# LSTM cell state moved into the idle PSUM gate bank, with the carry copy moved later in the step and a new wait before the next chunk's inputs

A Trainium2 kernel in raw Bass, reviewed for correctness before it was run.

## The reference

~~~python
import numpy as np
import jax
import jax.numpy as jnp
def _softmax(x, axis=-1):
    return jax.nn.softmax(x, axis=axis)
def _gelu(x):
    return jax.nn.gelu(x, approximate=True)
def _silu(x):
    return jax.nn.silu(x)
def _sigmoid(x):
    return jax.nn.sigmoid(x)
def _layernorm(x, axis=-1, eps=1e-05):
    m = jnp.mean(x, axis=axis, keepdims=True)
    v = jnp.var(x, axis=axis, keepdims=True)
    return (x - m) / jnp.sqrt(v + eps)
def _scatter_add(tgt, idx, src, axis=0):
    return tgt.at[idx].add(src)
def _segment_sum(src, seg, n):
    return jax.ops.segment_sum(src, seg, n)
kernel_name = 'mk_adaln_attn_ffn_d1_seqx_r8_1b65b6'
def setup_inputs(seed: int=0):
    np.random.seed(seed)
    _w = jnp.asarray
    def _rec_inputs():
        import jax
        import jax.numpy as jnp
        _rk = jax.random.key(seed)
        x = -5.13e-06 + 0.01765 * jax.random.normal(jax.random.fold_in(_rk, 1), (4, 256, 128), jnp.float32)
        _lenS = 256 - jax.random.randint(jax.random.fold_in(_rk, 7), (4,), 0, max(1, 256 // 4) + 1, jnp.int32)
        _lenS2 = 256 - jax.random.randint(jax.random.fold_in(_rk, 8), (4,), 0, max(1, 256 // 4) + 1, jnp.int32)
        cond_1024 = 0.0061147 + 1.02565 * jax.random.normal(jax.random.fold_in(_rk, 11), (4, 128), jnp.float32)
        return (x, cond_1024)
    x, cond_1024 = _rec_inputs()
    def _L0_cond_setup():
        import math
        import jax, jax.numpy as jnp
        import numpy as np
        EPS = 1e-07
        MAX_TANH_ARG = 1.0 - 1e-05
        def _norm(x):
            return jnp.sqrt(jnp.sum(x * x, axis=-1, keepdims=True)).clip(EPS)
        def logmap0(x):
            n = _norm(x)
            return jnp.arctanh(jnp.clip(n, EPS, MAX_TANH_ARG)) * x / n
        def expmap0(v):
            n = _norm(v)
            return jnp.tanh(n) * v / n
        def mobius_add(x, y):
            x2 = jnp.sum(x * x, -1, keepdims=True)
            y2 = jnp.sum(y * y, -1, keepdims=True)
            xy = jnp.sum(x * y, -1, keepdims=True)
            num = (1 + 2 * xy + y2) * x + (1 - x2) * y
            den = (1 + 2 * xy + x2 * y2).clip(EPS)
            return num / den
        def plin(x, w, b):
            return expmap0(logmap0(x) @ w + b)
        def layer_norm(x, eps=1e-06):
            m = x.mean(-1, keepdims=True)
            v = ((x - m) ** 2).mean(-1, keepdims=True)
            return (x - m) / jnp.sqrt(v + eps)
        def _beta(a, b):
            return math.exp(math.lgamma(a) + math.lgamma(b) - math.lgamma(a + b))
        D, H, FF = (128, 16, 512)
        HD = D // H
        BETA_N = _beta(D / 2, 0.5)
        BETA_H = _beta(HD / 2, 0.5)
        def _to_heads(p):
            B, S, _ = p.shape
            t = logmap0(p).reshape(B, S, H, HD) * (BETA_H / BETA_N)
            return expmap0(jnp.transpose(t, (0, 2, 1, 3)))
        def _from_heads(ph):
            B, _, S, _ = ph.shape
            t = logmap0(ph) * (BETA_N / BETA_H)
            t = jnp.transpose(t, (0, 2, 1, 3)).reshape(B, S, D)
            return expmap0(t)
        key = jax.random.key(seed)
        ks = jax.random.split(key, 20)
        B, S = (4, 128)
        x = expmap0(0.02 * jax.random.normal(ks[0], (B, S, D), jnp.float32))
        t_emb = jax.random.normal(ks[1], (B, 1, D), jnp.float32)
        g = lambda k, sh: 0.02 * jax.random.normal(k, sh, jnp.float32)
        return {'x': x, 't_emb': t_emb, 'w_q': g(ks[2], (D, D)), 'b_q': jnp.zeros((D,), jnp.float32), 'w_k': g(ks[3], (D, D)), 'b_k': jnp.zeros((D,), jnp.float32), 'w_v': g(ks[4], (D, D)), 'b_v': jnp.zeros((D,), jnp.float32), 'w_o': g(ks[5], (D, D)), 'b_o': jnp.zeros((D,), jnp.float32), 'w_f1': g(ks[6], (D, FF)), 'b_f1': jnp.zeros((FF,), jnp.float32), 'w_f2': g(ks[7], (FF, D)), 'b_f2': jnp.zeros((D,), jnp.float32), 'w_ada': g(ks[8], (D, 6 * D)), 'b_ada': jnp.zeros((6 * D,), jnp.float32)}
    _L0_cond_all = _L0_cond_setup()
    _L0_cond_in = {k: v for k, v in _L0_cond_all.items() if k in ('w_q', 'b_q', 'w_k', 'b_k', 'w_v', 'b_v', 'w_o', 'b_o', 'w_f1', 'b_f1', 'w_f2', 'b_f2', 'w_ada', 'b_ada')}
    del _L0_cond_all
    def _L0_attn_setup():
        import math
        import jax, jax.numpy as jnp
        import numpy as np
        D_MODEL = 128
        N_HEADS = 16
        D_K = D_MODEL // N_HEADS
        D_C = 32
        B, S = (2, 256)
        key = jax.random.key(seed)
        ks = jax.random.split(key, 7)
        sd = lambda fan_in: 1.0 / math.sqrt(fan_in)
        return {'x': jax.random.normal(ks[0], (B, S, D_MODEL), dtype=jnp.float32), 'W_dq': jax.random.uniform(ks[1], (D_MODEL, D_C), minval=-sd(D_MODEL), maxval=sd(D_MODEL), dtype=jnp.float32), 'W_uq': jax.random.uniform(ks[2], (D_C, N_HEADS * D_K), minval=-sd(D_C), maxval=sd(D_C), dtype=jnp.float32), 'W_dkv': jax.random.uniform(ks[3], (D_MODEL, D_C), minval=-sd(D_MODEL), maxval=sd(D_MODEL), dtype=jnp.float32), 'W_uk': jax.random.uniform(ks[4], (D_C, N_HEADS * D_K), minval=-sd(D_C), maxval=sd(D_C), dtype=jnp.float32), 'W_uv': jax.random.uniform(ks[5], (D_C, N_HEADS * D_K), minval=-sd(D_C), maxval=sd(D_C), dtype=jnp.float32), 'W_o': jax.random.uniform(ks[6], (N_HEADS * D_K, D_MODEL), minval=-sd(N_HEADS * D_K), maxval=sd(N_HEADS * D_K), dtype=jnp.float32)}
    _L0_attn_all = _L0_attn_setup()
    _L0_attn_in = {k: v for k, v in _L0_attn_all.items() if k in ('W_dq', 'W_uq', 'W_dkv', 'W_uk', 'W_uv', 'W_o')}
    del _L0_attn_all
    def _L0_cond2_setup():
        import jax, jax.numpy as jnp
        import numpy as np
        import math
        N, T, D, H = (64, 64, 128, 128)
        key = jax.random.key(seed)
        k1, k2, k3, k4 = jax.random.split(key, 4)
        x = jax.random.normal(k1, (N, T, D), dtype=jnp.float32)
        h0 = jax.random.normal(k2, (N, H), dtype=jnp.float32)
        Wx = jax.random.normal(k3, (D, 4 * H), dtype=jnp.float32) / math.sqrt(D)
        Wh = jax.random.normal(k4, (H, 4 * H), dtype=jnp.float32) / math.sqrt(H)
        b = jnp.zeros((4 * H,), dtype=jnp.float32)
        return {'x': x, 'h0': h0, 'Wx': Wx, 'Wh': Wh, 'b': b}
    _L0_cond2_all = _L0_cond2_setup()
    _L0_cond2_in = {k: v for k, v in _L0_cond2_all.items() if k in ('Wx', 'Wh', 'b')}
    del _L0_cond2_all
    def _L0_ffn_setup():
        import jax, jax.numpy as jnp
        import numpy as np
        N_EMBD = 128
        N_STATE = 512
        key = jax.random.key(seed)
        k_x, k_w1, k_b1, k_w2, k_b2 = jax.random.split(key, 5)
        x = jax.random.normal(k_x, (4, 256, N_EMBD), dtype=jnp.float32)
        w1 = jax.random.normal(k_w1, (N_EMBD, N_STATE), dtype=jnp.float32) * (1.0 / np.sqrt(N_EMBD))
        b1 = jax.random.normal(k_b1, (N_STATE,), dtype=jnp.float32) * 0.02
        w2 = jax.random.normal(k_w2, (N_STATE, N_EMBD), dtype=jnp.float32) * (1.0 / np.sqrt(N_STATE))
        b2 = jax.random.normal(k_b2, (N_EMBD,), dtype=jnp.float32) * 0.02
        return {'x': x, 'w1': w1, 'b1': b1, 'w2': w2, 'b2': b2}
    _L0_ffn_all = _L0_ffn_setup()
    _L0_ffn_in = {k: v for k, v in _L0_ffn_all.items() if k in ('w1', 'b1', 'w2', 'b2')}
    del _L0_ffn_all
    return {'x': x, 'cond_1024': cond_1024, 'L0_cond_w_q': _L0_cond_in['w_q'], 'L0_cond_b_q': _L0_cond_in['b_q'], 'L0_cond_w_k': _L0_cond_in['w_k'], 'L0_cond_b_k': _L0_cond_in['b_k'], 'L0_cond_w_v': _L0_cond_in['w_v'], 'L0_cond_b_v': _L0_cond_in['b_v'], 'L0_cond_w_o': _L0_cond_in['w_o'], 'L0_cond_b_o': _L0_cond_in['b_o'], 'L0_cond_w_f1': _L0_cond_in['w_f1'], 'L0_cond_b_f1': _L0_cond_in['b_f1'], 'L0_cond_w_f2': _L0_cond_in['w_f2'], 'L0_cond_b_f2': _L0_cond_in['b_f2'], 'L0_cond_w_ada': _L0_cond_in['w_ada'], 'L0_cond_b_ada': _L0_cond_in['b_ada'], 'L0_attn_W_dq': _L0_attn_in['W_dq'], 'L0_attn_W_uq': _L0_attn_in['W_uq'], 'L0_attn_W_dkv': _L0_attn_in['W_dkv'], 'L0_attn_W_uk': _L0_attn_in['W_uk'], 'L0_attn_W_uv': _L0_attn_in['W_uv'], 'L0_attn_W_o': _L0_attn_in['W_o'], 'L0_cond2_Wx': _L0_cond2_in['Wx'], 'L0_cond2_Wh': _L0_cond2_in['Wh'], 'L0_cond2_b': _L0_cond2_in['b'], 'L0_ffn_w1': _L0_ffn_in['w1'], 'L0_ffn_b1': _L0_ffn_in['b1'], 'L0_ffn_w2': _L0_ffn_in['w2'], 'L0_ffn_b2': _L0_ffn_in['b2']}
def reference(x, cond_1024, L0_cond_w_q, L0_cond_b_q, L0_cond_w_k, L0_cond_b_k, L0_cond_w_v, L0_cond_b_v, L0_cond_w_o, L0_cond_b_o, L0_cond_w_f1, L0_cond_b_f1, L0_cond_w_f2, L0_cond_b_f2, L0_cond_w_ada, L0_cond_b_ada, L0_attn_W_dq, L0_attn_W_uq, L0_attn_W_dkv, L0_attn_W_uk, L0_attn_W_uv, L0_attn_W_o, L0_cond2_Wx, L0_cond2_Wh, L0_cond2_b, L0_ffn_w1, L0_ffn_b1, L0_ffn_w2, L0_ffn_b2):
    import jax
    import jax.numpy as jnp
    def _L0_cond_ref(x, t_emb, w_q, b_q, w_k, b_k, w_v, b_v, w_o, b_o, w_f1, b_f1, w_f2, b_f2, w_ada, b_ada):
        import math
        import jax, jax.numpy as jnp
        import numpy as np
        EPS = 1e-07
        MAX_TANH_ARG = 1.0 - 1e-05
        def _norm(x):
            return jnp.sqrt(jnp.sum(x * x, axis=-1, keepdims=True)).clip(EPS)
        def logmap0(x):
            n = _norm(x)
            return jnp.arctanh(jnp.clip(n, EPS, MAX_TANH_ARG)) * x / n
        def expmap0(v):
            n = _norm(v)
            return jnp.tanh(n) * v / n
        def mobius_add(x, y):
            x2 = jnp.sum(x * x, -1, keepdims=True)
            y2 = jnp.sum(y * y, -1, keepdims=True)
            xy = jnp.sum(x * y, -1, keepdims=True)
            num = (1 + 2 * xy + y2) * x + (1 - x2) * y
            den = (1 + 2 * xy + x2 * y2).clip(EPS)
            return num / den
        def plin(x, w, b):
            return expmap0(logmap0(x) @ w + b)
        def layer_norm(x, eps=1e-06):
            m = x.mean(-1, keepdims=True)
            v = ((x - m) ** 2).mean(-1, keepdims=True)
            return (x - m) / jnp.sqrt(v + eps)
        def _beta(a, b):
            return math.exp(math.lgamma(a) + math.lgamma(b) - math.lgamma(a + b))
        D, H, FF = (128, 16, 512)
        HD = D // H
        BETA_N = _beta(D / 2, 0.5)
        BETA_H = _beta(HD / 2, 0.5)
        def _to_heads(p):
            B, S, _ = p.shape
            t = logmap0(p).reshape(B, S, H, HD) * (BETA_H / BETA_N)
            return expmap0(jnp.transpose(t, (0, 2, 1, 3)))
        def _from_heads(ph):
            B, _, S, _ = ph.shape
            t = logmap0(ph) * (BETA_N / BETA_H)
            t = jnp.transpose(t, (0, 2, 1, 3)).reshape(B, S, D)
            return expmap0(t)
        ada = t_emb @ w_ada + b_ada
        sh_msa, sc_msa, g_msa, sh_mlp, sc_mlp, g_mlp = jnp.split(ada, 6, axis=-1)
        residual = x
        xn = layer_norm(logmap0(x))
        xm = expmap0(xn * (1 + sc_msa) + sh_msa)
        q = _to_heads(plin(xm, w_q, b_q))
        k = _to_heads(plin(xm, w_k, b_k))
        v = _to_heads(plin(xm, w_v, b_v))
        qt, kt, vt = (logmap0(q), logmap0(k), logmap0(v))
        scores = jnp.einsum('bhqd,bhkd->bhqk', qt, kt) / math.sqrt(HD)
        attn = jax.nn.softmax(scores, axis=-1)
        out_h = expmap0(jnp.einsum('bhqk,bhkd->bhqd', attn, vt))
        attn_out = plin(_from_heads(out_h), w_o, b_o)
        attn_t = g_msa * logmap0(attn_out)
        x = mobius_add(residual, expmap0(attn_t))
        residual = x
        xn = layer_norm(logmap0(x))
        xm = expmap0(xn * (1 + sc_mlp) + sh_mlp)
        ff = plin(plin(xm, w_f1, b_f1), w_f2, b_f2)
        ff_t = g_mlp * logmap0(ff)
        return mobius_add(residual, expmap0(ff_t))
    def _L0_attn_ref(x, W_dq, W_uq, W_dkv, W_uk, W_uv, W_o):
        import math
        import jax, jax.numpy as jnp
        import numpy as np
        D_MODEL = 128
        N_HEADS = 16
        D_K = D_MODEL // N_HEADS
        D_C = 32
        B, S = (2, 256)
        Bx, Sx, _ = x.shape
        c_q = x @ W_dq
        Q = (c_q @ W_uq).reshape(Bx, Sx, N_HEADS, D_K)
        c_kv = x @ W_dkv
        K = (c_kv @ W_uk).reshape(Bx, Sx, N_HEADS, D_K)
        V = (c_kv @ W_uv).reshape(Bx, Sx, N_HEADS, D_K)
        scores = jnp.einsum('bqhd,bkhd->bhqk', Q, K) / math.sqrt(D_K)
        causal = jnp.tril(jnp.ones((Sx, Sx), dtype=bool))
        scores = jnp.where(causal, scores, -jnp.inf)
        attn = jax.nn.softmax(scores, axis=-1)
        out = jnp.einsum('bhqk,bkhd->bqhd', attn, V).reshape(Bx, Sx, N_HEADS * D_K)
        return out @ W_o
    def _L0_cond2_ref(x, h0, Wx, Wh, b):
        import jax, jax.numpy as jnp
        import numpy as np
        import math
        N, T, D, H = (64, 64, 128, 128)
        Hdim = h0.shape[1]
        xW = jnp.einsum('ntd,dg->ntg', x, Wx) + b
        def step(carry, xw_t):
            prev_h, prev_c = carry
            a = xw_t + prev_h @ Wh
            i = jax.nn.sigmoid(a[:, :Hdim])
            f = jax.nn.sigmoid(a[:, Hdim:2 * Hdim])
            o = jax.nn.sigmoid(a[:, 2 * Hdim:3 * Hdim])
            g = jnp.tanh(a[:, 3 * Hdim:])
            next_c = f * prev_c + i * g
            next_h = o * jnp.tanh(next_c)
            return ((next_h, next_c), next_h)
        c0 = jnp.zeros_like(h0)
        _, hs = jax.lax.scan(step, (h0, c0), jnp.swapaxes(xW, 0, 1))
        return jnp.swapaxes(hs, 0, 1)
    def _L0_ffn_ref(x, w1, b1, w2, b2):
        import jax, jax.numpy as jnp
        import numpy as np
        N_EMBD = 128
        N_STATE = 512
        h = jax.nn.gelu(jnp.einsum('bse,eh->bsh', x, w1) + b1, approximate=False)
        return jnp.einsum('bsh,he->bse', h, w2) + b2
    x = x + _L0_attn_ref(_L0_cond_ref(x, cond_1024[:, None, :], L0_cond_w_q, L0_cond_b_q, L0_cond_w_k, L0_cond_b_k, L0_cond_w_v, L0_cond_b_v, L0_cond_w_o, L0_cond_b_o, L0_cond_w_f1, L0_cond_b_f1, L0_cond_w_f2, L0_cond_b_f2, L0_cond_w_ada, L0_cond_b_ada), L0_attn_W_dq, L0_attn_W_uq, L0_attn_W_dkv, L0_attn_W_uk, L0_attn_W_uv, L0_attn_W_o)
    x = x + _L0_ffn_ref(_L0_cond2_ref(x, cond_1024, L0_cond2_Wx, L0_cond2_Wh, L0_cond2_b), L0_ffn_w1, L0_ffn_b1, L0_ffn_w2, L0_ffn_b2)
    return x
_drawn_inputs = setup_inputs
def setup_inputs(seed=0):
    import zlib
    import numpy as np
    out = dict(_drawn_inputs(seed))
    spreads = {'L0_cond_b_q': (0.0, 2.0),
     'L0_cond_b_k': (0.0, 2.0),
     'L0_cond_b_v': (0.0, 0.312),
     'L0_cond_b_o': (0.0, 0.1),
     'L0_cond_b_f1': (0.0, 0.1),
     'L0_cond_b_f2': (0.0, 0.1),
     'L0_cond_b_ada': (0.0, 0.1),
     'L0_cond2_b': (0.0, 0.1)}
    factors = {'L0_cond_w_q': 43.429,
     'L0_cond_w_k': 8.0,
     'L0_cond_w_v': 6.6,
     'L0_attn_W_dq': 64.0,
     'L0_attn_W_uq': 64.0,
     'L0_attn_W_uk': 64.0}
    for name, (base, spread) in spreads.items():
        noise = np.random.default_rng([zlib.crc32(name.encode()), seed]).standard_normal(out[name].shape)
        drawn = base * np.exp(spread * noise) if base else spread * noise
        out[name] = jnp.asarray(drawn.astype(out[name].dtype))
    for name, factor in factors.items():
        out[name] = (out[name] * factor).astype(out[name].dtype)
    return out
~~~

## The kernel before

This version passed the check below.

Parts that the change does not touch are left out, as marked.

~~~python
import math
from contextlib import ExitStack
import concourse.bass as bass
from concourse import mybir
ALU = mybir.AluOpType
ACT = mybir.ActivationFunctionType
AX = mybir.AxisListType
F32 = mybir.dt.float32
F16 = mybir.dt.float16
BF16 = mybir.dt.bfloat16
I32 = mybir.dt.int32
B, S, D, H = 4, 256, 128, 16
HD = D // H
FF = 512
P = 128
HALVES = S // P
TILES = B * HALVES
GROUP = 4
NG = H // GROUP
FC = FF // P
VP = 32
SIDE = TILES // 2
LN_EXP = "natural_log_exp_and_others"
TANH_EXP = "exp_and_others"
GELU = "gelu_and_others"
EPS = 1e-7
MAX_TANH_ARG = 1.0 - 1e-5
CLIP = math.atanh(0.9999899864196777)
LN_EPS = 1e-6
TINY = EPS * EPS
SERIES_TO = 0.25
def _beta(a, b):
    return math.exp(math.lgamma(a) + math.lgamma(b) - math.lgamma(a + b))
HEADS_UP = _beta(HD / 2, 0.5) / _beta(D / 2, 0.5)
SCALE = 1.0 / math.sqrt(HD)
MASKED = -1e30
QK_SCALE = 1024.0
SLOTS = 4
ROOT_BITS = float(0x5F1FFFF9)
ROOT_S = 0.375
ROOT_K = 0.703952253 * ROOT_S
ROOT_C = ROOT_K * 2.38924456
LN2 = math.log(2.0)
LN_BITS = LN2 / 2 ** 23
LN_FROM = -(127.0 - 0.0450466) * LN2
(X_SQ, ARG, IS_SMALL, LN_MINUS, LN_PLUS, N_SQ, ALPHA, V_FACTOR, ROOT, NEWTON, GUARDED) = range(11)
FRONT_COLS = 11
(A_IN, A_MOD, NORM_SQ, NORM_MOD, Y, Y_MOD, T1, T1_MOD, T2, T2_MOD, FACT, Y_FACTOR, XY, U_NORM, TANH_N, Y_SQ, X_WEIGHT,
 U_WEIGHT, DENOM, XSQ, RATIO, R_SQ, SMALL, SERIES, QUOT, LOG, EXPD, MEAN_SQ) = range(28)
SIDE_COLS = 28
STEPS = 32
CHUNKS = S // STEPS
GW = 4 * B
H_SCALE = 4096.0
W_SCALE = 16.0
A_SCALE = H_SCALE * W_SCALE
C_SCALE = 2.0 ** -9
C_LEAST = 2.0 ** -63
C_LEAST_BITS = 0x20000000
CW = 6
BF16_PARTS = 3
BIAS_ROWS = BF16_PARTS * 4
VW = HD + 1
def adaln_attention_lstm_ffn(nc, x, cond, w_q, b_q, w_k, b_k, w_v, b_v, w_o, b_o, w_f1, b_f1, w_f2, b_f2,
                             w_ada, b_ada, W_dq, W_uq, W_dkv, W_uk, W_uv, W_o, Wx, Wh, b_g, w1, b1, w2, b2, out):
    with ExitStack() as ctx:
        def sb(name, shape, dt=F32):
            return ctx.enter_context(nc.sbuf_tensor(name, shape, dt))
        def ps(name, shape, dt=F32):
            return ctx.enter_context(nc.psum_tensor(name, shape, dt))
        def sem(name):
            return ctx.enter_context(nc.semaphore(name))
# ... lines 73 to 148 left out
        bf1_rows = ada_b[:, 0:FF]
        coT = sb("coT", [P, 2, B, STEPS])
        qz = sb("qz", [P, 2, B, GROUP, STEPS])
        kT = sb("kT", [P, B, S])
        vbd = sb("vbd", [P, B, CHUNKS, H, VW])
# ... lines 154 to 158 left out
        bg_parts = p_mla[0:1].rearrange("p a n -> p (a n)").bitcast(BF16)[:, 0:BIAS_ROWS * D].rearrange("p (r n) -> p r n", n=D)
        gates = hn[:].rearrange("p a t h -> p (a t h)")[:, 0:6 * B * CW].rearrange("p (k a b s) -> p k a b s", k=2, a=3, b=B)
        cell_out = small[:, 0:2 * CW * B // TILES, :].rearrange("p k t -> p (k t)").rearrange("p (k b s) -> p k b s", k=2, b=B)
        cell_in1, cell_in0, gate_o = gates[:, :, 0], gates[:, :, 1], gates[:, :, 2, :, 0]
        gates_out = [bass.AP(hn, 3 * k * B * CW + 3, [[3 * TILES * H, P], [(B - 1) * CW + 4, 2], [B * CW - 1, 2], [CW, B]]) for k in range(2)]
        h_fac = sb("h_fac", [P, 2, B, 3])
        h0 = sb("h0", [P, B])
        h_parts = vaug[:].rearrange("p t h v -> p (t h v)").bitcast(F16)[:, 0:2 * S * B * 3].rearrange("p (a t b s) -> p a t b s", a=2, t=S, b=B)
# ... lines 167 to 256 left out
        coT_ready = sem("coT_ready")
        mqk_mm = sem("mqk_mm")
        mqk_ready = sem("mqk_ready")
        mv_mm = sem("mv_mm")
        mv_ready = sem("mv_ready")
        ms_mm = sem("ms_mm")
        mx_ready = sem("mx_ready")
        mp_ready = sem("mp_ready")
        mt_ready = sem("mt_ready")
        mpv_mm = sem("mpv_mm")
        mr_ready = sem("mr_ready")
        mo_normed = sem("mo_normed")
        mo_turned = sem("mo_turned")
        moT_ready = sem("moT_ready")
        h_ready = sem("h_ready")
        hb_ready = sem("hb_ready")
        h_consts = sem("h_consts")
        w1_ready = sem("w1_ready")
        gates_mm = sem("gates_mm")
        gates_act = sem("gates_act")
        cell_consts = sem("cell_consts")
        c_new = sem("c_new")
        o_ready = sem("o_ready")
        c_kept = sem("c_kept")
        c_inverse = sem("c_inverse")
        th_act = sem("th_act")
        ff_mm = sem("ff_mm")
        gel_ready = sem("gel_ready")
        y_mm = sem("y_mm")
        ld_b2 = sem("ld_b2")
        x_biased = sem("x_biased")
        y_ready = sem("y_ready")
        stored = [sem("stored_even"), sem("stored_odd")]
        block = ctx.enter_context(nc.Block())
        qk_f = q_tm[:].rearrange("p a t h d -> p (a t h) d")
        def doubled(a):
            return a.unsqueeze(2).to_broadcast([P, TILES * H, 2, HD])
        x_tiles = x.rearrange("b (h p) d -> p (b h) d", p=P)
        x_steps = x.rearrange("b (c t) d -> b t c d", t=STEPS)
        out_steps = out.rearrange("b (c t) d -> c t b d", t=STEPS)
        def row(a):
            return a.rearrange("(a n) -> a n", a=1)
        def spread(a, n=P):
            return row(a).partition_broadcast(n).rearrange("p a n -> p (a n)")
        def column(a, c):
            return a.rearrange("(c p) -> p c", c=c)
        UNITS = [(k, g, bp, jp) for k in range(HALVES) for g in range(NG) for bp in range(2) for jp in range(2)]
        PER_GROUP = 4
        PER_HALF = NG * PER_GROUP
        EVEN, ODD = (6, 0), (7, 1)
        def unit_count(c):
            return NG if c < 4 else 2 * NG
        def unit_base(c):
            return sum(unit_count(i) for i in range(c))
        def unit_of(c, u):
            if c == 0:
                return u, (0, 1, 2, 3), (3, 4, 0, 1)[u], u
            if c < 4:
                return u, (0, 1, 2, 3), 3 + u % 2, u % 2
            gp, bp, odd = u // 4, u // 2 % 2, u % 2
            return 2 * gp + odd, (2 * bp, 2 * bp + 1), (3, 0)[bp] + odd, 2 * bp + odd
        def bank_free(c, u):
            m = unit_base(c) + u
            if c == 0:
                return 0
            if c < 4 or (c == 4 and u < 2):
                return m - 1
            return m - 3 if c > 4 or u >= 4 else 0
# ... lines 325 to 329 left out
        PLAN = {
# ... lines 331 to 357 left out
        FFN_STEPS = [198, 203, 208, 224, 229, 234, 239, 248]
        FEED = dict(up=(0, 1, 2, 3), gelu=(4, 5), wo=4, down=(5, 6, 7, 8), result=9)
        FEED_LATE = dict(up=(0, 0, 1, 1), gelu=(2, 3), wo=2, down=(3, 4, 5, 6), result=7)
        VEC_GAP = "000101111100111010011101100001111000000000000000000000110000000100110000010"
        VEC_REST = "233343440402113030041334322004012020000000002222222000440023222000432023333"
        ACT_REST = "000000000000000100100000000120000000003000123030300000000000120012000100000"
        PE_REST = "000000000000000000000000000000000000100012121212003312222300000000000000000"
        SOON = 8
        INPUTS_AT = {STEPS - 5: (0, 1), STEPS - 4: (1, 3), STEPS - 3: (3, 5), STEPS - 2: (5, 7), STEPS - 1: (7, 9)}
# ... lines 367 to 370 left out
        BIASED = [199, 200, 201, 202, 203, 204, 205, 206]
        PIECES = [(c, 0, P) for c in range(CHUNKS - 1)] + [(CHUNKS - 1, 0, P - VP), (CHUNKS - 1, P - VP, P)]
        LAST = len(PIECES) - 1
# ... lines 374 to 433 left out
        def _(pool):
# ... lines 435 to 461 left out
            for i in range(BF16_PARTS):
                nc.gpsimd.affine_select(out=gate_cols[:], in_=gate_cols[:], compare_op=ALU.not_equal, fill=1.0, base=-4 * i,
                                        pattern=[[0, STEPS], [-1, 4], [0, B]], channel_multiplier=1).then_inc(masks, 1)
                pool.wait_ge(masks, 13 + i)
            pool.wait_ge(w_ready, 6)
# ... lines 467 to 480 left out
            pool.wait_ge(pv_mm, len(UNITS) // 2)
            nc.gpsimd.memset(cell_in1[:, :, :, 0:2], C_SCALE).then_inc(cell_consts, 1)
            nc.gpsimd.memset(cell_in1[:, :, :, 2:6:3], 0.0).then_inc(cell_consts, 1)
            nc.gpsimd.memset(cell_in1[:, :, :, 4], 0.5).then_inc(cell_consts, 1)
            nc.gpsimd.memset(cell_in0[:, :, :, 0], 0.0).then_inc(cell_consts, 1)
            nc.gpsimd.memset(cell_in0[:, :, :, 4], 0.5).then_inc(cell_consts, 1)
            nc.gpsimd.memset(cell_in0[:, 0, :, 3], 1.0 / C_LEAST).then_inc(cell_consts, 1)
            nc.gpsimd.memset(cell_in0[:, 0, :, 5], C_LEAST).then_inc(cell_consts, 1)
            nc.gpsimd.memset(h_off[:, :, :, 0], -1.0).then_inc(h_consts, 1)
            nc.gpsimd.memset(h_off[:, :, :, 1], 0.0).then_inc(h_consts, 1)
        @block.scalar
        def _(act):
# ... lines 493 to 497 left out
            def root(a, y):
# ... lines 499 to 502 left out
                act.wait_ge(act_ch, taken[1])
                nc.scalar.activation(y, y, ACT.Exp, scale=-0.5).then_inc(roots_out, 1)
            def squared(src):
                for k in range(2):
# ... lines 507 to 513 left out
            nc.scalar.activation(col(LN_PLUS), col(ARG), ACT.Ln, bias=1.0)
            nc.scalar.activation(col(LN_MINUS), col(ARG), ACT.Ln, bias=1.0, scale=-1.0).then_inc(ln_ready, 1)
            root(col(ARG), col(ROOT))
            squared(v_tm)
# ... lines 518 to 551 left out
            def exps(first, last):
                for w in range(first, last):
# ... lines 554 to 556 left out
                    nc.scalar.activation(p_cond[w % 6], bank[:, 2 * (w % 2):2 * (w % 2) + 2, :].rearrange("p k n -> p (k n)"),
                                         ACT.Exp, scale=SCALE / QK_SCALE ** 2).then_inc(exp_done, 1)
            def o_copy(g):
                act.wait_ge(pv_mm, 2 * (NG + g + 1))
                nc.scalar.activation(oTs[:, 2 + g, :].rearrange("p (s b) -> p b s", b=B),
                                     bank[:, 4, :].rearrange("p (b s) -> p b s", b=B), ACT.Copy).then_inc(o_copied, 1)
            def side(k):
# ... lines 564 to 573 left out
                def bent(n):
                    act.wait_ge(tanh_in, 2 * k + n + 1)
                    nc.scalar.activation(sm[:, k, TANH_N, :], sm[:, k, U_NORM, :], ACT.Tanh).then_inc(tanh_out, 1)
                act.wait_ge(oT_mm, k + 1)
                for i in range(2):
# ... lines 579 to 589 left out
                for n in range(2):
                    act.wait_ge(log_in, 2 * k + n + 1)
                    nc.scalar.activation(sm[:, k, EXPD, :], sm[:, k, LOG, :], ACT.Exp, scale=-1.0).then_inc(log_out, 1)
                    yield ("log1", "log2")[n]
                yield from sums(2, v_k, NORM_SQ)
# ... lines 595 to 661 left out
            def m_exp(c, u, part):
                m = unit_base(c) + u
                g, bs, at, _ = unit_of(c, u)
                n = STEPS * (c + 1)
                act.wait_ge(mx_ready, m + 1)
                if m >= 2:
# ... lines 668 to 672 left out
            def attend(c, i):
# ... lines 674 to 678 left out
                for part in range(2):
                    if i == at["qz"][part]:
# ... lines 681 to 683 left out
                        for j in (2 * part, 2 * part + 1):
                            nc.scalar.activation(qz[:, c % 2, :, j, :], bank[:, 2, P:2 * P].rearrange("p (b t) -> p b t", b=B), ACT.Copy,
                                                 scale=head_col[:, j:j + 1])
                if i == at["kt"]:
                    nc.scalar.activation(kT[:, :, STEPS * c:STEPS * c + STEPS], bank[:, 2, 2 * P:3 * P].rearrange("p (b t) -> p b t", b=B),
                                         ACT.Copy).then_inc(mqk_ready, 1)
                for j, i0 in enumerate(at["ex"]):
                    if i == i0:
                        m_exp(c, j // 2, j % 2)
                if i == at["ot"]:
                    act.wait_ge(mo_turned, c + 1)
                    nc.scalar.activation(oT[:, P * c:P * c + P].rearrange("p (t b) -> p b t", b=B),
                                         bank[:, 5, 2 * P:3 * P].rearrange("p (b t) -> p b t", b=B), ACT.Copy).then_inc(moT_ready, 1)
            for i in range(PLAN[0]["ot"] + 1):
                attend(0, i)
                if i == 8:
                    until(second, "second")
            until(second, "bent")
            def gelu(p, fs=range(FC)):
                c, a, z = PIECES[p]
                if fs[0] == 0:
                    act.wait_ge(ff_mm, p + 1)
                    if 2 <= p < LAST:
                        act.wait_ge(y_mm, p - 1)
                for f in fs:
                    nc.scalar.activation(gel[:, c % 2, f, a:z], bank[:, c % 2, f * P + a:f * P + z], ACT.Gelu,
                                         scale=1.0 / A_SCALE, bias=b1s[:, f:f + 1]).then_inc(gel_ready, 1)
            for t in range(S):
                k = t % 2
                src = bank[:, 6 + (t // STEPS) % 2, (t % STEPS) * GW:(t % STEPS + 1) * GW]
                act.wait_ge(gates_mm, t + 1)
                nc.scalar.activation(gates_out[k], src.rearrange("p (u v b) -> p u v b", u=2, v=2), ACT.Tanh, scale=1.0 / A_SCALE).then_inc(gates_act, 1)
                act.wait_ge(c_new, t + 1)
                nc.scalar.activation(h_fac[:, k, :, 1], cell_out[:, k, :, 5], ACT.Tanh, scale=1.0 / C_SCALE).then_inc(th_act, 1)
                for c in attending(t):
                    attend(c, t)
                if t == FFN_STEPS[0]:
                    nc.scalar.preload_act_table_set(GELU)
                go_on(second, ACT_REST, t)
                for p, i, feed in feeding(t):
                    for j in range(2):
                        if i == feed["gelu"][j]:
                            gelu(p, range(2 * j, 2 * j + 2))
            gelu(LAST)
        @block.vector
        def _(vec):
            counts = {}
            def go(ins, signal=None):
                s = dve if signal is None else signal
                ins.then_inc(s, 1)
                counts[id(s)] = counts.get(id(s), 0) + 1
                return s
            def done(s=dve):
                vec.wait_ge(s, counts[id(s)])
            def step(ins, signal=None):
                done(go(ins, signal))
            V = nc.vector
            def wide(a):
                return a.unsqueeze(2).to_broadcast([P, SIDE, D])
            def col(k):
                return small[:, k, :]
            vec.wait_ge(consts, 2)
            go(V.tensor_reduce(head_rows[:], ident[:].rearrange("p (j n) -> p j n", j=GROUP), AX.X, ALU.add))
            go(V.tensor_reduce(head_col[:], ident[:].rearrange("p (g j e) -> p j g e", g=NG, j=GROUP), AX.XY, ALU.add))
            done()
            go(V.tensor_copy(head_full[:].rearrange("p (g j d) -> p g j d", g=NG, j=GROUP),
                             head_rows[:].unsqueeze(1).unsqueeze(3).to_broadcast([P, NG, GROUP, HD])))
            go(V.tensor_scalar(head_col[:], head_col[:], SCALE, None, ALU.mult))
            vec.wait_ge(ld_x, 16)
            for t in range(TILES):
# ... lines 754 to 768 left out
            step(V.scalar_tensor_tensor(col(X_SQ), var, float(D), col(ARG), ALU.mult, ALU.add))
            step(V.tensor_scalar(col(ARG), col(X_SQ), TINY, None, ALU.max), roots_in)
            vec.wait_ge(cond_t, 1)
            go(V.tensor_copy(condT[:], bank[:, 0, 0:B]), cond_ready)
            go(V.tensor_copy(condR[:], bank[:, 0, 0:B].unsqueeze(2).to_broadcast([P, B, P])), cond_ready)
            go(V.tensor_copy(condS[:], bank[:, 0, 0:B].unsqueeze(1).to_broadcast([P, STEPS, B])), cond_ready)
            rsqrt(col(ARG), col(ROOT), col(NEWTON))
            step(V.tensor_tensor(col(ARG), col(ARG), col(ROOT), ALU.mult))
            step(V.tensor_scalar(col(ARG), col(ARG), MAX_TANH_ARG, None, ALU.min), ratio_ready)
            step(V.tensor_tensor(col(N_SQ), col(ARG), col(ARG), ALU.mult))
            go(V.tensor_scalar(col(IS_SMALL), col(ARG), SERIES_TO, None, ALU.is_lt))
            step(V.tensor_scalar(col(ALPHA), col(N_SQ), 1.0 / 13, None, ALU.mult))
            for k in (11, 9, 7, 5, 3):
                step(V.scalar_tensor_tensor(col(ALPHA), col(ALPHA), 1.0 / k, col(N_SQ), ALU.add, ALU.mult))
# ... lines 783 to 789 left out
            step(V.tensor_tensor(col(ARG), col(ARG), var, ALU.mult))
            step(V.tensor_scalar(col(ARG), col(ARG), LN_EPS, None, ALU.add), roots_in)
            vec.wait_ge(ld_adab, 16)
            go(V.tensor_scalar(ada_b[:, D:2 * D], ada_b[:, D:2 * D], 1.0, None, ALU.add))
            go(V.tensor_scalar(ada_b[:, 4 * D:5 * D], ada_b[:, 4 * D:5 * D], 1.0, None, ALU.add))
            done()
            for i in range(2):
# ... lines 797 to 804 left out
            for t in range(TILES):
                go(V.scalar_tensor_tensor(v_tm[:, t, :], ta[:, t, :], small[:, ARG, t:t + 1], ada[:, t // HALVES, 0, :], ALU.mult, ALU.add),
                   sq_in if t % 4 == 3 else None)
            vec.wait_ge(ada_mm, 3)
            go(V.tensor_tensor(adaR[:].rearrange("p s d -> p (s d)"), bank[:, 3, :], ada_b[:, 2 * D:6 * D], ALU.add), adaR_ready)
# ... lines 810 to 812 left out
            done()
            step(V.tensor_scalar(col(GUARDED), col(V_FACTOR), TINY, None, ALU.max), roots_in)
            rsqrt(col(GUARDED), col(V_FACTOR), col(NEWTON))
            step(V.tensor_scalar(col(V_FACTOR), col(V_FACTOR), CLIP, 1.0, ALU.mult, ALU.min))
# ... lines 817 to 832 left out
            step(V.tensor_reduce(nq[:, 0, :], hn_f, AX.X, ALU.add))
            go(V.tensor_scalar(hn_x, hn_g, TINY, None, ALU.max), roots_in)
            go(V.tensor_scalar(nq[:, 1, :], nq[:, 0, :], TINY, None, ALU.max), roots_in)
            rsqrt(hn_x, hn_g, hn_t, 1)
            rsqrt(nq[:, 1, :], nq[:, 0, :], nq[:, 2, :])
# ... lines 838 to 865 left out
            def side(k):
# ... lines 867 to 875 left out
                def root(a, y, wide=1):
                    def at(name):
                        return sm[:, k, name:name + wide, :].rearrange("p a n -> p (a n)")
                    done(late)
                    on(V.tensor_scalar(at(y).bitcast(I32), at(a).bitcast(I32), -0.5, ROOT_BITS, ALU.mult, ALU.add))
                    yield
                    done(late)
# ... lines 883 to 1074 left out
                done(late)
                on(V.tensor_scalar(at(A_IN), at(A_IN), LN_EPS, None, ALU.add))
                yield
                for i in range(SIDE):
# ... lines 1079 to 1103 left out
                else:
                    for f in range(FC):
# ... lines 1106 to 1110 left out
                        if f:
                            done(late)
                            for i in range(2):
                                ns = slice(256 * i, 256 * i + 256)
                                ins = V.tensor_tensor(f1q[:, 0, ns], f1q[:, 0, ns], f1q[:, f, ns], ALU.add)
                                go(ins, f1_sq) if f == FC - 1 and i else on(ins)
                                yield
                vec.wait_ge(f1_norm, k + 1)
                on(V.tensor_scalar(at(A_IN), bank[:, base[0], 0:SIDE] if k else at(NORM_SQ), TINY, None, ALU.max))
                yield
                yield from root(A_IN, FACT)
# ... lines 1122 to 1151 left out
            until(first, "end")
            go(V.memset(h_fac[:], 0.0))
            until(second, "first")
            def m_max(c, u):
                m = unit_base(c) + u
                g, bs, at, _ = unit_of(c, u)
                n = STEPS * (c + 1)
                vec.wait_ge(ms_mm, m + 1)
                if m >= 2:
# ... lines 1161 to 1163 left out
            def m_turn(c, u, part):
                m = unit_base(c) + u
                g, bs, _, to = unit_of(c, u)
                n = STEPS * (c + 1) * len(bs) // 2
                vec.wait_ge(mp_ready, 2 * m + part + 1)
                if NG * c + g >= 2:
                    vec.wait_ge(mpv_mm, NG * c + g - 1)
                V.transpose(pt_mla[:, to, n * part:n * (part + 1)], p_mla[:, m % 2, n * part:n * (part + 1)]).then_inc(mt_ready, 1)
            def attend(c, i):
                at = PLAN[c]
                for part in range(2):
                    if i == at["vb"][part]:
                        bs = slice(2 * part, 2 * part + 2)
                        vec.wait_ge(mv_mm, c + 2 if c else part + 1)
                        V.tensor_tensor(vbd[:, bs, c, :, 0:HD],
                                        bank[:, 7 if c == 0 and part == 0 else 2, 256 * part:256 * part + 256].rearrange("p (b h d) -> p b h d", b=2, d=HD),
                                        head_full[:].rearrange("p (h d) -> p h d", d=HD).unsqueeze(1).to_broadcast([P, 2, H, HD]),
                                        ALU.mult).then_inc(mv_ready, 1)
# ... lines 1182 to 1187 left out
                if i == at["nm"]:
                    vec.wait_ge(mpv_mm, NG * (c + 1))
                    if c:
                        vec.wait_ge(mo_turned, c)
                    tr = bank[:, 5, 0:H * VW].rearrange("p (h v) -> p h v", v=VW)
                    go(V.reciprocal(rdm[:], tr[:, :, HD]), mr_ready)
                    done(mr_ready)
                    V.tensor_tensor(mo[:], tr[:, :, 0:HD], rdm[:].unsqueeze(2).to_broadcast([P, H, HD]), ALU.mult).then_inc(mo_normed, 1)
            vec.wait_ge(cell_consts, 7)
            vec.wait_ge(h_consts, 2)
            attend(0, PLAN[0]["vb"][0])
            for q in range(2):
                for u in (2 * q, 2 * q + 1):
                    m_max(0, u)
                if q:
                    attend(0, PLAN[0]["vb"][1])
                for u in (2 * q, 2 * q + 1):
                    for part in range(2):
                        m_turn(0, u, part)
            attend(0, PLAN[0]["nm"])
            until(second, "second")
            def result(p):
                c, a, z = PIECES[p]
                vec.wait_ge(x_biased, c + 1)
                vec.wait_ge(y_mm, p + 1)
                if 2 <= p < LAST:
                    vec.wait_ge(stored[c % 2], 16 * (c // 2))
                V.tensor_tensor(o_sb[a:z, c % 2, :], bank[a:z, 2 + c % 2, 0:D], x_tb[a:z, c, :], ALU.add).then_inc(y_ready, 1)
            for t in range(S):
                k = t % 2
                vec.wait_ge(gates_act, t + 1)
                if t:
                    vec.wait_ge(c_inverse, t)
                V.tensor_tensor_scan(cell_out[:, k].rearrange("p b s -> p (b s)"), cell_in0[:, k].rearrange("p b s -> p (b s)"),
                                     cell_in1[:, k].rearrange("p b s -> p (b s)"), 0.0, ALU.mult, ALU.add).then_inc(c_new, 1)
                V.tensor_scalar(h_fac[:, k, :, 2], gate_o[:, k], 1.0, 0.5 * H_SCALE, ALU.add, ALU.mult).then_inc(o_ready, 1)
                go_on(second, VEC_GAP, t)
                if t < S - 1:
                    vec.wait_ge(c_new, t + 1)
                    V.tensor_scalar(cell_in0[:, 1 - k, :, 5].bitcast(I32), cell_out[:, k, :, 5].bitcast(I32), C_LEAST_BITS, None,
                                    ALU.bitwise_or).then_inc(c_kept, 1)
                vec.wait_ge(th_act, t + 1)
                vec.wait_ge(o_ready, t + 1)
                V.tensor_tensor(h_off[:, t, :, 2], h_fac[:, k, :, 2], h_fac[:, k, :, 1], ALU.mult).then_inc(h_ready, 1)
                vec.wait_ge(h_ready, t + 1)
                V.tensor_tensor_scan(h_low[:, t].rearrange("p b s -> p (b s)"), h_fac[:, k].rearrange("p b s -> p (b s)"),
                                     h_off[:, t].rearrange("p b s -> p (b s)"), 0.0, ALU.mult, ALU.subtract).then_inc(hb_ready, 1)
                if t < S - 1:
                    vec.wait_ge(c_kept, t + 1)
                    V.reciprocal(cell_in0[:, 1 - k, :, 3], cell_in0[:, 1 - k, :, 5]).then_inc(c_inverse, 1)
                for c in attending(t):
                    attend(c, t)
                go_on(second, VEC_REST, t)
                if t in BIASED:
                    c = BIASED.index(t)
                    if c == 0:
                        vec.wait_ge(ld_b2, 16)
                    go(V.tensor_tensor(x_tb[:, c, :], x_tb[:, c, :], b2_rows, ALU.add), x_biased)
                for p, i, feed in feeding(t):
                    if i == feed["result"]:
                        result(p)
            result(LAST)
        @block.tensor
        def _(pe):
            T = nc.tensor
            pe.wait_ge(consts, 2)
            pe.wait_ge(ld_ada, 32)
            T.transpose(bank[:, 0, 0:B], cond4[:], ident[0:B, 0:B]).then_inc(cond_t, 1)
            pe.wait_ge(cond_ready, 3)
            for bb in range(B):
                ins = T.matmul(bank[:, 1 + bb // 2, bb % 2 * 2 * D:(bb % 2 + 1) * 2 * D], condR[:, bb], ada_w[:, 0:2 * D], start=True, stop=True)
                if bb % 2:
                    ins.then_inc(ada_mm, 1)
            T.matmul(bank[:, 3, :], condS[:].rearrange("p t b -> p (t b)"), ada_w[:, 2 * D:6 * D], start=True, stop=True).then_inc(ada_mm, 1)
            for k in range(2):
                pe.wait_ge(sq_in, k + 1)
                for t in range(4):
                    ins = T.transpose(bank[:, k, t * P:(t + 1) * P], v_tm[:, 4 * k + t, :], ident[:])
# ... lines 1266 to 1302 left out
            def scores(w):
                k, g, bp, jp = UNITS[w]
                if w >= 2:
                    pe.wait_ge(exp_done, w - 1)
                if k == 0 and bp == 0:
                    pe.wait_ge(kT_ready, max(g + 1, 2 * min(w, 1) + 2))
                    pe.wait_ge(qT_ready, g + 1)
# ... lines 1310 to 1317 left out
            def values(q):
# ... lines 1319 to 1323 left out
                if bp == 0:
                    if k == 0 and g >= 2:
                        pe.wait_ge(o_copied, g - 1)
                    if k:
# ... lines 1328 to 1342 left out
            def side(k):
# ... lines 1344 to 1392 left out
                for c in range(SIDE):
                    for f in range(FC):
                        if k and FC * c + f == 6:
                            pe.wait_ge(f1_sq, SIDE + 1)
                            for i in range(SIDE):
# ... lines 1398 to 1401 left out
                        ins = T.matmul(bank[:, base[1], c * P:(c + 1) * P], f1T[:, f, c * P:(c + 1) * P], wf2[:, f, :], start=(f == 0), stop=(f == FC - 1))
                        if c == SIDE - 1 and f == FC - 1:
                            ins.then_inc(f2_mm, 1)
                        yield
                yield "end"
            def m_scores(c, q, part):
# ... lines 1408 to 1423 left out
                if part:
                    for g, _, at, _ in pair:
                        rows = slice(32 * g, 32 * g + 32)
                        T.matmul(bank[:, at, 0:len(bs) * n].rearrange("p (b n) -> p b n", n=n)[:, :, n - STEPS:n], sel32[rows, :],
                                 mask32[rows, :].unsqueeze(1).to_broadcast([32, len(bs), STEPS]),
                                 start=False, stop=True, skip_group_check=True, tile_position=(32 * g, 0)).then_inc(ms_mm, 1)
            def m_values(c, g, first_kb, end_kb):
                n = STEPS * (c + 1)
                us = [u for u in range(unit_count(c)) if unit_of(c, u)[0] == g]
                if first_kb == 0:
# ... lines 1434 to 1438 left out
                for kb in range(first_kb, end_kb):
                    for u in us:
                        _, bs, _, place = unit_of(c, u)
                        for i, b in enumerate(bs):
                            ins = T.matmul(bank[32 * b:32 * b + 32, 5, g * GROUP * VW:(g + 1) * GROUP * VW],
                                           pt_mla[:, place, i * n + kb * STEPS:i * n + (kb + 1) * STEPS],
                                           vbd[:, b, kb, GROUP * g:GROUP * (g + 1), :].rearrange("p j v -> p (j v)"),
                                           start=(kb == 0), stop=(kb == c), skip_group_check=True, tile_position=(0, 32 * b))
                if end_kb == c + 1:
                    ins.then_inc(mpv_mm, 1)
            def attend(c, i):
# ... lines 1450 to 1463 left out
                for part in range(2):
                    if i == at["vp"][part]:
                        if part == 0 and c:
                            pe.wait_ge(mqk_ready, c + 1)
                        for b in range(2 * part, 2 * part + 2):
                            for j in range(GROUP):
                                ins = T.matmul(bank[32 * j:32 * j + 32, 7 if c == 0 and part == 0 else 2, b * P:(b + 1) * P],
                                               coT[:, c % 2, b, :], w_mla[:, 2, :],
                                               start=True, stop=True, skip_group_check=True, tile_position=(0, 32 * j))
# ... lines 1473 to 1549 left out
            def ffn_up(p, fs=range(FC)):
                c, a, z = PIECES[p]
                if fs[0] == 0:
                    pe.wait_ge(hb_ready, STEPS * c + z // B)
                    if p == 0:
                        pe.wait_ge(w1_ready, 3)
                    if p >= 2:
                        pe.wait_ge(gel_ready, FC * (p if p == LAST else p - 1))
                for f in fs:
                    for i, (w, h) in enumerate(((0, h_off), (1, h_off), (0, h_low))):
                        ins = T.matmul(bank[:, c % 2, f * P + a:f * P + z], w1_parts[:, w, f * P:(f + 1) * P],
                                       h[:, c * STEPS + a // B:c * STEPS + z // B, :, 2].rearrange("p t b -> p (t b)"), start=(i == 0), stop=(i == 2))
                if fs[-1] == FC - 1:
                    ins.then_inc(ff_mm, 1)
            def ffn_down(p, parts):
                c, a, z = PIECES[p]
                y = bank[a:z, 2 + c % 2, 0:D]
                at = dict(tile_position=(0, a)) if z - a <= VP else {}
                for i in parts:
                    if i == 0:
                        if 2 <= p < LAST:
                            pe.wait_ge(y_ready, p - 1)
                        T.matmul(y, oT[:, c * P + a:c * P + z], wo_m[:], start=True, stop=False, **at)
                    else:
                        pe.wait_ge(gel_ready, FC * p + i)
                        ins = T.matmul(y, gel[:, c % 2, i - 1, a:z], w2s[:, i - 1, :], start=False, stop=(i == FC), **at)
                if parts[-1] == FC:
                    ins.then_inc(y_mm, 1)
            for t in range(S):
                acc = bank[:, 6 + (t // STEPS) % 2, (t % STEPS) * GW:(t % STEPS + 1) * GW]
                if t:
                    pe.wait_ge(h_ready, t)
                def add(w, h):
                    for g in range(4):
                        ins = T.matmul(acc[:, g * B:(g + 1) * B], w[:, g, :], h, start=False, stop=True, skip_group_check=True)
                    return ins
                if t:
                    add(wha, h_off[:, t - 1, :, 2])
                    add(whb, h_off[:, t - 1, :, 2])
                    pe.wait_ge(hb_ready, t)
                    add(wha, h_low[:, t - 1, :, 2]).then_inc(gates_mm, 1)
                for c in attending(t):
                    attend(c, t)
                go_on(second, PE_REST, t)
                if t < 4:
                    pe.wait_ge(gates_act, t + 1)
                    first_inputs(0, (t,), SOON, STEPS)
                if t % STEPS in INPUTS_AT and t < S - STEPS:
                    inputs_of(t // STEPS + 1, range(*INPUTS_AT[t % STEPS]))
                for p, i, feed in feeding(t):
                    for f in range(FC):
                        if i == feed["up"][f]:
                            ffn_up(p, range(f, f + 1))
                    if i == feed["wo"]:
                        ffn_down(p, range(0, 1))
                    for f in range(FC):
                        if i == feed["down"][f]:
                            ffn_down(p, range(f + 1, f + 2))
            ffn_down(LAST, range(0, 1))
            ffn_up(LAST)
            ffn_down(LAST, range(1, FC + 1))
_INS = ['x', 'cond_1024', 'L0_cond_w_q', 'L0_cond_b_q', 'L0_cond_w_k', 'L0_cond_b_k', 'L0_cond_w_v', 'L0_cond_b_v',
        'L0_cond_w_o', 'L0_cond_b_o', 'L0_cond_w_f1', 'L0_cond_b_f1', 'L0_cond_w_f2', 'L0_cond_b_f2', 'L0_cond_w_ada',
        'L0_cond_b_ada', 'L0_attn_W_dq', 'L0_attn_W_uq', 'L0_attn_W_dkv', 'L0_attn_W_uk', 'L0_attn_W_uv', 'L0_attn_W_o',
        'L0_cond2_Wx', 'L0_cond2_Wh', 'L0_cond2_b', 'L0_ffn_w1', 'L0_ffn_b1', 'L0_ffn_w2', 'L0_ffn_b2']
def kernel(**inputs):
    import numpy as np
    import concourse.bacc as bacc
    from concourse.bass_utils import run_bass_kernel_spmd
    nc = bacc.Bacc("TRN2", target_bir_lowering=False, num_devices=1)
    arrays, args = {}, []
    for name in _INS:
        a = np.ascontiguousarray(inputs[name])
        arrays[f"in_{name}"] = a
        args.append(nc.dram_tensor(f"in_{name}", a.shape, mybir.dt.from_np(a.dtype), kind="ExternalInput").ap())
    args.append(nc.dram_tensor("out_y", (B, S, D), F32, kind="ExternalOutput").ap())
    adaln_attention_lstm_ffn(nc, *args)
    r = run_bass_kernel_spmd(nc, [arrays], core_ids=[0])
    return r.results[0]["out_y"]
~~~

## The change

The LSTM step is a latency chain between the Scalar and Vector engines. The change writes the cell scan's output into whichever of banks 6 and 7 does not hold the current chunk's gates, so that the Scalar engine's tanh reads it from PSUM rather than SBUF. Near the end of a chunk, where the tensor engine fills that bank with the next chunk's inputs, the cell falls back to the old SBUF buffer and the tensor engine first waits on `c_kept`. The copy of the carried cell now follows the tanh and the hidden-state product, which keeps two engines from reading the bank together and takes the copy off the critical path.

~~~diff
--- before.py
+++ after.py
@@ -286,8 +286,13 @@
         ld_b2 = sem("ld_b2")
         x_biased = sem("x_biased")
         y_ready = sem("y_ready")
         stored = [sem("stored_even"), sem("stored_odd")]
+        def cell_of(t):
+            if t % STEPS >= STEPS - 4 and t < S - STEPS:
+                return cell_out[:, t % 2]
+            other = bank[:, 6 + (t // STEPS + 1) % 2, (t % 2) * 32:(t % 2) * 32 + B * CW]
+            return other.rearrange("p (b s) -> p b s", s=CW)
         block = ctx.enter_context(nc.Block())
         qk_f = q_tm[:].rearrange("p a t h d -> p (a t h) d")
         def doubled(a):
             return a.unsqueeze(2).to_broadcast([P, TILES * H, 2, HD])
@@ -713,9 +718,9 @@
                 src = bank[:, 6 + (t // STEPS) % 2, (t % STEPS) * GW:(t % STEPS + 1) * GW]
                 act.wait_ge(gates_mm, t + 1)
                 nc.scalar.activation(gates_out[k], src.rearrange("p (u v b) -> p u v b", u=2, v=2), ACT.Tanh, scale=1.0 / A_SCALE).then_inc(gates_act, 1)
                 act.wait_ge(c_new, t + 1)
-                nc.scalar.activation(h_fac[:, k, :, 1], cell_out[:, k, :, 5], ACT.Tanh, scale=1.0 / C_SCALE).then_inc(th_act, 1)
+                nc.scalar.activation(h_fac[:, k, :, 1], cell_of(t)[:, :, 5], ACT.Tanh, scale=1.0 / C_SCALE).then_inc(th_act, 1)
                 for c in attending(t):
                     attend(c, t)
                 if t == FFN_STEPS[0]:
                     nc.scalar.preload_act_table_set(GELU)
@@ -1217,19 +1222,18 @@
                 k = t % 2
                 vec.wait_ge(gates_act, t + 1)
                 if t:
                     vec.wait_ge(c_inverse, t)
-                V.tensor_tensor_scan(cell_out[:, k].rearrange("p b s -> p (b s)"), cell_in0[:, k].rearrange("p b s -> p (b s)"),
+                V.tensor_tensor_scan(cell_of(t).rearrange("p b s -> p (b s)"), cell_in0[:, k].rearrange("p b s -> p (b s)"),
                                      cell_in1[:, k].rearrange("p b s -> p (b s)"), 0.0, ALU.mult, ALU.add).then_inc(c_new, 1)
                 V.tensor_scalar(h_fac[:, k, :, 2], gate_o[:, k], 1.0, 0.5 * H_SCALE, ALU.add, ALU.mult).then_inc(o_ready, 1)
                 go_on(second, VEC_GAP, t)
-                if t < S - 1:
-                    vec.wait_ge(c_new, t + 1)
-                    V.tensor_scalar(cell_in0[:, 1 - k, :, 5].bitcast(I32), cell_out[:, k, :, 5].bitcast(I32), C_LEAST_BITS, None,
-                                    ALU.bitwise_or).then_inc(c_kept, 1)
                 vec.wait_ge(th_act, t + 1)
                 vec.wait_ge(o_ready, t + 1)
                 V.tensor_tensor(h_off[:, t, :, 2], h_fac[:, k, :, 2], h_fac[:, k, :, 1], ALU.mult).then_inc(h_ready, 1)
+                if t < S - 1:
+                    V.tensor_scalar(cell_in0[:, 1 - k, :, 5].bitcast(I32), cell_of(t)[:, :, 5].bitcast(I32), C_LEAST_BITS, None,
+                                    ALU.bitwise_or).then_inc(c_kept, 1)
                 vec.wait_ge(h_ready, t + 1)
                 V.tensor_tensor_scan(h_low[:, t].rearrange("p b s -> p (b s)"), h_fac[:, k].rearrange("p b s -> p (b s)"),
                                      h_off[:, t].rearrange("p b s -> p (b s)"), 0.0, ALU.mult, ALU.subtract).then_inc(hb_ready, 1)
                 if t < S - 1:
@@ -1593,8 +1597,10 @@
                 go_on(second, PE_REST, t)
                 if t < 4:
                     pe.wait_ge(gates_act, t + 1)
                     first_inputs(0, (t,), SOON, STEPS)
+                if t % STEPS == STEPS - 4 and t < S - STEPS:
+                    pe.wait_ge(c_kept, t)
                 if t % STEPS in INPUTS_AT and t < S - STEPS:
                     inputs_of(t // STEPS + 1, range(*INPUTS_AT[t % STEPS]))
                 for p, i, feed in feeding(t):
                     for f in range(FC):
~~~

## The check

The check is the build for the chip, then a run in the instruction-level simulator with its race detector on. The run must end, and the outputs must be finite and agree with the reference within bounds. The ways it can end:

A. it passes
B. a data race: two accesses to the same memory (SBUF, PSUM or DRAM) that nothing orders, a PSUM bank conflict among them
C. a semaphore race: a wait that different increments can meet, or an increment or clear that is not ordered with a wait and can change what the wait sees
D. deadlock or hang: instructions wait on each other for ever, whether the build finds the cycle, the simulator stops, or the run times out
E. NaN or inf turns up in an output or on the way
F. wrong values: finite, but they differ from the reference by more than the check allows
G. a read of memory that was never written or still holds another tile's data, or an access out of bounds
H. the build refuses the kernel: no space, an operand or instruction that the hardware rules do not allow, or a check of the builder such as low-precision accumulation
I. the chip stops the program with an error

## The review, before the run

**Who uses the "other" bank.** Gates of step t lie in bank `6 + (t // STEPS) % 2`, and `cell_of(t)` uses the opposite one, columns 0..23 or 32..55. Inside the loop the visible FFN uses banks 0 to 3. Attention uses 2 to 5, plus 0 and 1 from chunk 4 on. `EVEN, ODD = (6, 0), (7, 1)` reads best as indexed by side: side 0 on 6 and 7 before the loop, side 1 on 0 and 1 during it. That matches `unit_of` keeping off banks 0 and 1 for chunks 1 to 3. The remaining user is `inputs_of(t // STEPS + 1, ...)`, which fills exactly the other bank.

**Boundary against `inputs_of`, the least trusted place.** `INPUTS_AT` begins at `STEPS - 5: (0, 1)`, so the tensor engine runs item 0 at t % 32 == 27. The SBUF fallback begins at `t % STEPS >= STEPS - 4`, which is 28, and the new wait also sits at 28.
- At t = 27 the scan writes bank 7, columns 32..55. The tanh reads them, and then the `bitwise_or` copy reads them.
- In tensor-engine iteration 27, item 0 follows the gate matmuls. The visible waits by then are `h_ready` and `hb_ready` at 27, which cover steps up to 26 only.
- If item 0 writes bank 7, nothing orders it against the scan, the tanh or the copy of step 27.

The body of `inputs_of` is not shown, but nine items fit one bias matmul plus four gates times two sources (x and attention output). `gate_cols` spans STEPS × 4 × B = 512 columns, so the bias covers a whole bank, and as the opening item it would set `start=True`. Item 0 is unlikely to be a transpose of `x_tb`. `BIASED` adds b2 to its last chunk at t = 206, before `inputs_of(7)` starts at t = 219, and the Scalar loop shows no copy-out for one.

The Trainium skill's PSUM page says two engines on one bank and quadrant at once collide even at different columns. Here the columns overlap too, so a late scan would also replace bias values of the next chunk's steps 2 and 3. Guard and fallback at `STEPS - 5` would close it. The pass case rests on item 0 not touching the bank.

**The wait at 28.** `c_kept` gets one increment per step, so `pe.wait_ge(c_kept, 28)` covers step 27's copy. That copy follows `th_act`, so the tanh is covered as well. Iteration 28 already waits on `hb_ready` 28, issued after that copy, so there is no cycle. Items 1 to 8 are safe.

**Vector against Scalar in the bank.** The scan signals `c_new`, the tanh waits on it, and the copy runs after `vec.wait_ge(th_act, t + 1)`. Their accesses never overlap. Dropping the direct `c_new` wait is safe, because `th_act` at t + 1 implies it.

**Slot reuse.** `cell_of(t + 2)` reuses the parity slot after the `th_act` and `c_kept` waits of step t.

**Carry path.** The `c_kept` wait still precedes the reciprocal, and the next scan waits on `c_inverse`. The earlier reader of `cell_in0[:, 1 - k]` is scan t − 1, which is finished. Increments number 255 and the largest wait is 255.

**Chunk changes.** At t = 32 bank 6 has had its last gate read, since vector waits on `gates_act`. From t = 224 no inputs follow, so using PSUM throughout is sound. `first_inputs` at t < 4 writes the gate bank, not the other.

**Hardware rules.** The scan has two SBUF inputs and a 4-byte PSUM output. The bitwise copy has one PSUM input. The slices are contiguous 24-column runs inside one bank.

**Uninitialised data and numerics.** The scan writes all 24 columns before any read. The arithmetic stays fp32 and unchanged.

Chances: A 31, B 58, C 1, D 2, E 1, F 4, G 1, H 2, I 0.

Forecast: B

## The result

The version failed with a data race.

~~~text
PsumBankConflict: PSUM bank conflict (core 0): DVE WRITE(bank) and the earlier PE WRITE(bank) both use PSUM bank 7, partitions 0-31, and nothing orders them: the earlier instruction is PE instruction #1191 and engine DVE is only synchronized with PE instructions through #1190. Two engines may not access one 2048-byte PSUM bank within the same 32-partition quadrant at the same time, reads included and whether or not their bytes overlap (here partitions 0-127 on PE and 0-127 on DVE): the bank is one single-ported RAM per partition and the hardware does not arbitrate. On trn2 the NEFF runs to completion and NRT reports TRAINIUM_NC_ERROR_TYPE_PSUM_COLLISION (NRT_EXEC_COMPLETED_WITH_ERR, code 1004), a colliding read can return corrupted data and a colliding Activation or DVE write is mostly dropped; measured for every pairing of a PE write, an Activation read or write and a DVE read or write in one block, clean across quadrants and across banks. Order the two with a semaphore wait, or put them on different banks. (neuron-cc's scheduler fences such pairs, in a pass concourse does not run; Tile serializes the accesses to each PSUM bank.)
Prior Instruction I-7931 :  PE Matmult out=[dt.float32@bank_set+3584:[[4096, 128], [1, 512]]] in=[dt.bfloat16@gate_cols_set:[[512, 12], [1, 512]], dt.bfloat16@bg_rows_set:[[128, 12], [1, 128]]] start_tensor_calc=True stop_tensor_calc=True tile_size=(32, 128) tile_position=(0, 0) 
Current Instruction I-3185 : DVE TensorScalarPtr wait:S[c_inverse]>=27 out=[dt.float32@bank_set+3616:[[4096, 128], [1, 24]]] in=[dt.float32@hn_set+96:[[384, 128], [1, 24]], 0, dt.float32@hn_set+72:[[384, 128], [1, 24]]] op0=AluOpType.mult reverse0=False op1=AluOpType.add reverse1=False apply_transpose=False is_tensor_scalar_addr=False is_scalar_tensor_tensor=True is_tensor_tensor_scan=True negate_second_output=False  update:S[c_new]++1
  F
~~~

## The repair

A later version passed the same check. Against the failing version:

~~~diff
--- before.py
+++ after.py
@@ -282,19 +282,19 @@
         th_act = sem("th_act")
         ff_mm = sem("ff_mm")
         gel_ready = sem("gel_ready")
         y_mm = sem("y_mm")
         ld_b2 = sem("ld_b2")
         x_biased = sem("x_biased")
         y_ready = sem("y_ready")
         stored = [sem("stored_even"), sem("stored_odd")]
         def cell_of(t):
-            if t % STEPS >= STEPS - 4 and t < S - STEPS:
+            if t % STEPS >= STEPS - 5 and t < S - STEPS:
                 return cell_out[:, t % 2]
             other = bank[:, 6 + (t // STEPS + 1) % 2, (t % 2) * 32:(t % 2) * 32 + B * CW]
             return other.rearrange("p (b s) -> p b s", s=CW)
         block = ctx.enter_context(nc.Block())
         qk_f = q_tm[:].rearrange("p a t h d -> p (a t h) d")
         def doubled(a):
             return a.unsqueeze(2).to_broadcast([P, TILES * H, 2, HD])
         x_tiles = x.rearrange("b (h p) d -> p (b h) d", p=P)
         x_steps = x.rearrange("b (c t) d -> b t c d", t=STEPS)
@@ -1592,19 +1592,19 @@
                     add(whb, h_off[:, t - 1, :, 2])
                     pe.wait_ge(hb_ready, t)
                     add(wha, h_low[:, t - 1, :, 2]).then_inc(gates_mm, 1)
                 for c in attending(t):
                     attend(c, t)
                 go_on(second, PE_REST, t)
                 if t < 4:
                     pe.wait_ge(gates_act, t + 1)
                     first_inputs(0, (t,), SOON, STEPS)
-                if t % STEPS == STEPS - 4 and t < S - STEPS:
+                if t % STEPS == STEPS - 5 and t < S - STEPS:
                     pe.wait_ge(c_kept, t)
                 if t % STEPS in INPUTS_AT and t < S - STEPS:
                     inputs_of(t // STEPS + 1, range(*INPUTS_AT[t % STEPS]))
                 for p, i, feed in feeding(t):
                     for f in range(FC):
                         if i == feed["up"][f]:
                             ffn_up(p, range(f, f + 1))
                     if i == feed["wo"]:
                         ffn_down(p, range(0, 1))
~~~

## Which parts matter

Each of these was run through the same check:

- only the part of the repair at lines 291 to 291 (from `if t % STEPS >= STEPS - 4 and t < S - STEPS:`) of the failing version: passed the check
- only the part of the repair at lines 1601 to 1601 (from `if t % STEPS == STEPS - 4 and t < S - STEPS:`) of the failing version: failed with a data race, as before

## Why

**The fault.** Two limits disagree by one step. `cell_of` falls back to SBUF from `t % STEPS >= STEPS - 4`, which is 28. The tensor engine starts filling the same bank at `STEPS - 5: (0, 1)`, which is 27. Step 27 of a chunk therefore still puts the cell in PSUM while `inputs_of` opens the next chunk there. The new wait also sits at 28, one iteration after that first fill.

**Placing the message.**
- The scan carries `wait:S[c_inverse]>=27`. The code writes `vec.wait_ge(c_inverse, t)`, so this is t = 27.
- Its output is `bank_set+3616`. Bank 7 starts at 7 × 512 = 3584, and 3616 − 3584 = 32 is the odd-parity offset `(t % 2) * 32`.
- The PE instruction reads `gate_cols` and `bg_rows` on 12 rows, which equals `BIAS_ROWS`. It writes all 512 columns of bank 7 with `start_tensor_calc=True`. This is the bias matmul that opens chunk 1, issued in tensor-engine iteration 27.

**Why nothing orders them.** In iteration 27 the tensor engine has waited for `h_ready` and `hb_ready` at 27, which come from vector step 26. It issues the gate matmuls of step 27, increments `gates_mm`, and then goes on to the bias matmul. The vector engine reaches its scan through `gates_act` at 28, which rests on `gates_mm` at 28. That covers the gate matmuls and not the bias matmul behind them. The message says the same: DVE is synchronized through #1190, and the bias matmul is #1191. Which matmul #1190 is, the message does not print; the last gate matmul of the trip would fit.

The same pair recurs whenever `t % 32 == 27` and t < 224. That is seven trips, from 27 to 219. The tool reported the first.

**The repair.** The run with line 291 alone passed, so the fallback limit is the cure. With `STEPS - 5`, step 27 writes `cell_out` in SBUF, and the last step of that chunk to use the PSUM cell is 26. In vector order, step 26's scan, its tanh (through `th_act`) and its carry copy all come before the `h_low` scan that raises `hb_ready` to 27. Iteration 27 already waits for that value before the bias matmul. This removes the conflicting access, so it does more than silence the check.

Line 1601 alone failed with the race as before. Moved to iteration 27, `pe.wait_ge(c_kept, t)` waits for 27 increments, which ends with step 26's copy. The scan of step 27 still goes to bank 7, and no earlier count can cover it.

With line 291 changed, the wait is not needed for the check at its new place. `hb_ready` at 27 already stands behind the same copy. Removing the wait altogether was not run.

**Not settled.** The body of `inputs_of` is not printed, but the message identifies its first item well enough. The values the failing version would have produced are not shown.

## On a chip

It can do harm on a chip, because the PSUM page says the hardware does not arbitrate, raises `PSUM_COLLISION` and mostly drops the colliding vector write when the accesses overlap in time. Without overlap the bytes still clash by the code: a scan after the bias matmul replaces columns 32 to 55, the next chunk's bias for its step 2 and half of its step 3, and a scan before it loses the cell to the bias unless the tanh and the carry copy have both read it first. How the two would fall in time on a chip was not run.

## The review in hindsight

The review was right, and named the exact trip. The deciding step was to set two tables side by side: "the tensor engine runs item 0 at t % 32 == 27", while the SBUF fallback "begins at `t % STEPS >= STEPS - 4`, which is 28". It then listed the waits the tensor engine had taken and found that they "cover steps up to 26 only".

The hidden body of `inputs_of` was handled by inference. `gate_cols` spans 512 columns and nine items fit one bias matmul plus eight others, so item 0 fills a whole bank with `start=True`. The tool's operands confirm that.

One remark was right but wider than needed. "Guard and fallback at `STEPS - 5` would close it" names both edits, which are the ones the repair made; the fallback alone passed too. The review's own remark that `hb_ready` at 27 covers steps up to 26 already showed that the moved guard adds nothing.

## What to carry to other kernels

When a buffer moves into a bank that another engine fills on a schedule, take the first entry of that schedule and the last trip that uses the buffer, and check that the boundary matches with real step numbers. A wait orders only the steps its count reaches: moved to trip 27 with its count still t, it ended with step 26, and the run with the wait alone still raced, while ending the use one step sooner passed. Between two engines, PSUM has to be checked by whole bank and quadrant, so here the one opening matmul counts against the vector engine's access to any column in the bank.
